# A change to a kernel

A Trainium2 kernel in raw Bass. Each change is traced through the code before it is run; then its result is given, and at the end why.

## The inputs

From the reference program:

~~~python
kernel_name = 'mk_sandwich_d1_jaxref_r8_be3f50'
~~~

The reference program's inputs, by name, type and shape:

~~~text
L0_attn_x: float32 [8, 1024, 128]
L0_attn_Wq: float32 [512, 128]
L0_attn_Wk: float32 [512, 128]
L0_attn_Wv: float32 [512, 128]
L0_attn_Wo: float32 [128, 512]
L0_ffn_router_prob: float32 [4, 256, 4]
L0_ffn_norm_w: float32 [128]
L0_ffn_norm_b: float32 [128]
L0_ffn_q_w: float32 [128, 128]
L0_ffn_q_b: float32 [128]
L0_ffn_k_w: float32 [128, 128]
L0_ffn_k_b: float32 [128]
L0_ffn_v_w: float32 [128, 128]
L0_ffn_v_b: float32 [128]
L0_ffn_o_w: float32 [128, 128]
L0_ffn_o_b: float32 [128]
~~~

## The kernel

This version passes the check below. Parts that the changes do not touch are left out, as marked.

~~~python
from contextlib import ExitStack
import concourse.bass as bass
from concourse import mybir
F32 = mybir.dt.float32
F32R = mybir.dt.float32r
BF16 = mybir.dt.bfloat16
ALU = mybir.AluOpType
ACT = mybir.ActivationFunctionType
AX_X = mybir.AxisListType.X
P = 128
B, T, E = 8, 1024, 128
H1, D1 = 8, 64
H2, D2 = 8, 16
EXPERTS = 4
NT = T // P
QT = 512
PAIRS, GROUPS = H1 // 2, H2 // 4
SCALE1, SCALE2 = D1 ** -0.5, E ** -0.5
EPS = 1e-5
NB, NP = 6, 6
NG = 3
UP, UG = 20, 64
SEL = 96
BIGNEG = -3.0e38
def width(t):
    return E >> (t * P // (T // EXPERTS))
def causal_units(qt):
    k = qt * 4
    return [[(kb, 0, 0)] for kb in range(k + 1)] + [[(k + 1, P, 0)], [(k + 2, 2 * P, 0), (k + 3, 3 * P, 2 * P)]]
UNITS1 = [(qt, blocks, h) for qt in range(2) for blocks in causal_units(qt) for h in range(2)]
assert len(UNITS1) == UP
QT0_UNITS = sum(qt == 0 for qt, _, _ in UNITS1)
def unit_width(blocks):
    kb, q0, c0 = blocks[-1]
    return c0 + QT - q0
def staged(jobs, ahead):
    out = [("stage", j) for j in jobs[:ahead]]
    for n, j in enumerate(jobs):
        out += [j] + [("stage", k) for k in jobs[n + ahead:n + ahead + 1]]
    return out
def merged(a, b):
    out, k = [], 0
    for n, j in enumerate(a):
        out.append(j)
        while k * len(a) < len(b) * (n + 1):
            out.append(b[k])
            k += 1
    return out
def prep_pair(p):
    stacks = staged([("stk1", p, h, w, c) for h in range(2) for w in "qk" for c in range(2)], NG)
    maxima = [[("max1", p, h, qb, c) for qb in range(NT) for c in range(2) if c == 0 or qb >= 4]
              + [("dg1", p, h, 0)] for h in range(2)]
    cut = stacks.index(("stk1", p, 0, "k", 1)) + 1
    return stacks[:cut] + merged(maxima[0], stacks[cut:]) + merged(maxima[1], rotate(p + 1))
def rotate(p):
    return [("qk", p, t2) for t2 in range(4)] if p < PAIRS else []
def prep_group(g):
    stacks = staged([("stk2", g, h, w, c) for h in range(4) for w in "qk" for c in range(2)], 4)
    cuts = [stacks.index(("stk2", g, h, "k", 1)) + 1 for h in range(4)]
    jobs = stacks[:cuts[0]]
    for h in range(4):
        maxima = [("max2", g, h, qb, c) for qb in range(NT) for c in range(2)]
        for n, k in enumerate({2: [0, 1], 3: [2]}.get(h, [])):
            maxima[9 * n:9 * n] = [("dg2", g, k)]
            maxima[9 * n + 4:9 * n + 4] = [("inj2", g, k, 0)]
            maxima[9 * n + 6:9 * n + 6] = [("inj2", g, k, 1)]
        jobs += merged(maxima, stacks[cuts[h]:cuts[h + 1]] if h < 3 else []) + [("neg2", g, h)]
    return jobs + [("dg2", g, 3), ("inj2", g, 3, 0), ("inj2", g, 3, 1)]
def norm_in_halves(n):
    return [(k, n, c) for k in ("stats", "norm") for c in range(2)]
TAKE_IN = norm_in_halves("x") + [("y0T", c) for c in range(2)]
VALUES = [("V", t) for t in range(NT)]
PROJECT = [("oproj", c) for c in range(2)] + norm_in_halves("proj")
MIDDLE = ([("x1", c) for c in range(2)] + norm_in_halves("y") + norm_in_halves("xn")
          + [("xnT", c) for c in range(2)] + [("proj2", t) for t in range(NT)])
TRANSPOSE_OUT = [("o2T", c, g) for c in range(2) for g in range(2)]
FINISH = ([("aoT", c) for c in range(2)] + [("resid", c) for c in range(2)] + [("fproj", c) for c in range(2)]
          + norm_in_halves("f") + [("add", c) for c in range(2)])
STORE = [("store", c) for c in range(2)]
COST = {"stage": 0.05, "qk": 2.0, "stk1": 1.0, "stk2": 0.8, "max1": 0.6, "max2": 0.6, "dg1": 0.9, "dg2": 1.3, "neg2": 0.4,
        "inj2": 0.8, "sum1": 0.9, "recip": 0.9, "repeat": 1.0, "scale": 0.7, "stats": 1.2, "norm": 0.8, "oproj": 3.6, "V": 0.9,
        "proj2": 0.7, "o2T": 0.8, "aoT": 0.5, "y0T": 0.5, "xnT": 0.5, "resid": 1.6, "fproj": 1.0, "add": 0.6,
        "x1": 0.6, "store": 0.0, "loadA": 0.0, "loadB": 0.0}
def beside(side, jobs, first, slots):
    total, spent = sum(COST[j[0]] for j in jobs), 0.0
    for j in jobs:
        side.setdefault(first + min(slots - 1, int(spent * slots / total)), []).append(j)
        spent += COST[j[0]]
def divide(p, qt):
    return [("sum1", p, qt)] + [("recip", p, qt, n) for n in range(2)] + [("repeat", p, qt), ("scale", p, qt)]
def causal_phase(finish, middle):
    side = {}
    for p in range(PAIRS):
        for h in range(2):
            side.setdefault(UP * p + 1, []).append(("dg1", p, h, 1))
        if p:
            beside(side, divide(p - 1, 1), UP * p + 3, QT0_UNITS - 2)
    if finish:
        beside(side, TRANSPOSE_OUT + [("loadB",), ("loadA",)] + FINISH + STORE, 1, UP)
    else:
        side.setdefault(0, [])[:0] = [("loadB",), ("loadA",)] if middle else [("loadA",)]
    if middle:
        beside(side, MIDDLE, UP + 4, 2 * UP - 6)
    for p in range(PAIRS):
        beside(side, divide(p, 0), UP * p + QT0_UNITS + 3, UP - QT0_UNITS - 3)
        beside(side, prep_pair(p + 1) if p + 1 < PAIRS else prep_group(0) if middle else [], UP * p, UP)
    items = []
    assert all(j[0] != "dg2" for u in range(UP * (PAIRS - 1) + QT0_UNITS - 1) for j in side.get(u, []))
    for u in range(UP * PAIRS):
        items.append(("unit1", u))
        if u % 2 and u >= 3:
            items.append(("pv1", u - 3))
        items += side.get(u, [])
    return items + [("pv1", UP * PAIRS - 2)]
def routed_phase(causal_before):
    side = {}
    if causal_before:
        beside(side, divide(PAIRS - 1, 1), 0, 5)
        beside(side, TAKE_IN, 5, UG // 2)
    beside(side, prep_group(1), 0, UG)
    if causal_before:
        beside(side, rotate(0), UG - 8, 8)
        beside(side, VALUES + PROJECT, UG, UG - 4)
        beside(side, prep_pair(0), UG, UG)
    side.setdefault(UG - 2, []).append(("oev", 0, 0))
    side.setdefault(UG + 2, []).append(("oev", 0, 1))
    side.setdefault(2 * UG - 2, []).append(("oev", 1, 0))
    items = []
    for u in range(UG * GROUPS):
        items.append(("unit2", u))
        if u % 4 == 1 and u >= 5:
            items.append(("pv2", u - 5))
        items += side.get(u, [])
    return items + [("pv2", UG * GROUPS - 4), ("oev", 1, 1)]
PHASES = {
    "first": [("x1_free",), ("loadA",)] + TAKE_IN + rotate(0) + VALUES + prep_pair(0),
    "causal0": causal_phase(False, False),
    "second": divide(PAIRS - 1, 1) + PROJECT + TAKE_IN + rotate(0) + VALUES + prep_pair(0),
    "causal1": causal_phase(False, True),
    "routed0": routed_phase(True),
    "causal": causal_phase(True, True),
    "routed": routed_phase(True),
    "last": TRANSPOSE_OUT + [("loadB",)] + FINISH + STORE + MIDDLE + prep_group(0),
    "routed_last": routed_phase(False) + TRANSPOSE_OUT + FINISH + STORE,
}
LINKS = {"stats": 3, "dg1": 2, "neg2": 1, "o2T": 1, "resid": 1}
ACT_FREES = ("y0T", "V", "xnT", "aoT", "oproj", "stk1", "stk2", "sum1", "repeat", "inj2")
PE_JOBS = ("qk", "max1", "max2", "proj2", "o2T", "fproj") + ACT_FREES
def key1(item):
    return item[0] == "stk1" and item[3] == "k"
def act_frees(item):
    return item[0] in ACT_FREES and not key1(item)
def increments(item):
    k = item[0]
    if k == "unit1":
        qt, blocks, _ = UNITS1[item[1] % UP]
        adds = {0: 0, 1: 2 - qt}.get(blocks[0][0], len(blocks))
        return {"s_ready": 1, "exp_done": 1, **({"sum_done": adds} if adds else {})}
    if k == "unit2":
        return {"s_ready": 1, "exp_done": 1}
    if k in ("pv1", "pv2"):
        return {"pv_done": 2 if k == "pv1" else 4}
    if k in ("loadA", "loadB"):
        return {"xa_loaded" if k == "loadA" else "xb_loaded": 16}
    if k == "x1_free":
        return {"out_stored": 16}
    if k == "store":
        return {"out_stored": 16}
    if k == "oev":
        return {"evac_done": 1}
    if k == "stage":
        return {"stage_done": 1, **({} if key1(item[1]) else {"low_done": 1})}
    out = {}
    if k in PE_JOBS:
        out["m_ready"] = 1
    if k in ACT_FREES:
        out["evac_done"] = 1
    if not act_frees(item):
        out["vec_done"] = 1
    if k == "qk":
        out["rope_done"] = 1
    if k == "stats":
        out["pow_done"] = 1
    links = LINKS.get(k, 0) if k != "dg1" or item[3] == 0 else 0
    if links:
        out["link"] = links
    return out
SEMS = ("s_ready", "exp_done", "sum_done", "pv_done", "m_ready", "evac_done", "vec_done", "rope_done",
        "link", "xa_loaded", "xb_loaded", "out_stored", "stage_done", "pow_done", "low_done")
TOTAL = {n: {s: sum(increments(i).get(s, 0) for i in items) for s in SEMS} for n, items in PHASES.items()}
AFTER = {}
for _n, _items in PHASES.items():
    _c = dict.fromkeys(SEMS, 0)
    for _i in _items:
        for _s, _k in increments(_i).items():
            _c[_s] += _k
            AFTER[_n, _s, _i] = _c[_s]
class Count:
    def __init__(self, phase, before, loop=None):
        self.phase, self.before, self.loop = phase, before, loop
    def plus(self, sem, k):
        v = sum(TOTAL[n][sem] for n in self.before) + k
        if self.loop is not None:
            v = self.loop * (TOTAL["causal"][sem] + TOTAL["routed"][sem]) + v
        return v
    def start(self, sem):
        return self.plus(sem, 0)
    def after(self, sem, item):
        return self.plus(sem, AFTER.get((self.phase, sem, item), 0))
    def known(self, sem, item):
        return (self.phase, sem, item) in AFTER
BANKED = {n: [i for i in items if i[0] in PE_JOBS + ("unit1", "unit2")] for n, items in PHASES.items()}
BANK_AT = {n: {i: k for k, i in enumerate(items)} for n, items in BANKED.items()}
STACKS = {n: [i for i in items if i[0] in ("stk1", "stk2")] for n, items in PHASES.items()}
ROPES = {n: [i for i in items if i[0] == "qk"] for n, items in PHASES.items()}
def causal_routed_kernel(nc, x, wqk, wv, wo, w2, ow, bias2, o_b, norm_w, norm_b, rope_c, rope_s,
                         ident_in, mask_in, out):
    with ExitStack() as ctx:
        def sb(name, shape, dt=F32):
            return ctx.enter_context(nc.sbuf_tensor(name, shape, dt))
        def bank(name):
            return ctx.enter_context(nc.psum_tensor(name, [P, QT], F32))
        wqk_sb = sb("wqk_sb", [P, PAIRS, 4 * D1])
        wv_sb = sb("wv_sb", [P, H1 * D1])
        wo_sb = sb("wo_sb", [P, PAIRS, E])
        w2_sb = sb("w2_sb", [P, 3 * E])
        ow_sb = sb("ow_sb", [P, E])
# ... lines 228 to 248 left out
        stk = sb("stk", [P, 2, 8, T], F32R)
        stage2 = sb("stage2", [P, 2, 2, 4, P])
        qk2 = sb("qk2", [P, NT, 2, H2, D2])
        v2 = sb("v2", [P, NT, H2, 2 * D2])
        probs = sb("probs", [P, NP, QT])
        ot = sb("ot", [P, PAIRS, T])
        attn = ot[:, PAIRS - 1].rearrange("p (t e) -> p t e", t=NT)
        dg = sb("dg", [P, 4, QT], F32R)
        acc = sb("acc", [P, 2, 2, QT])
        mx = sb("mx", [P, 2, NT, 2])
        mx2 = sb("mx2", [P, 2, NT, 2])
        m8 = sb("m8", [P, 2, NT])
        m8n = sb("m8n", [P, 2, NT])
        m2n = sb("m2n", [P, 4, NT])
        st = sb("st", [P, NT, 6])
        sums = sb("sums", [P, NT, 2])
        diff = sb("diff", [P, NT])
        diff2 = sb("diff2", [P, NT])
        mean = sb("mean", [P, 2, NT])
        vpart = sb("vpart", [P, NT])
        zero = sb("zero", [P, 1])
        var = sb("var", [P, NT])
        rstd = sb("rstd", [P, 2, NT])
        neghalf = sb("neghalf", [P, NT])
        rz = sb("rz", [P, 4, 4])
        ring = [bank(f"ring{n}") for n in range(NB)]
        O = [bank(f"attn{n}") for n in range(2)]
        sems = {n: ctx.enter_context(nc.semaphore(n)) for n in SEMS}
        s_ready, exp_done, sum_done, pv_done = (sems[n] for n in SEMS[:4])
        m_ready, evac_done, vec_done, rope_done = (sems[n] for n in SEMS[4:8])
        link, xa_loaded, xb_loaded, out_stored, stage_done, pow_done, low_done = (sems[n] for n in SEMS[8:])
        w_loaded = ctx.enter_context(nc.semaphore("w_loaded"))
        const_done = ctx.enter_context(nc.semaphore("const_done"))
        vec_consts = ctx.enter_context(nc.semaphore("vec_consts"))
        def pair_ops(p, h):
            s = stk[:, p % 2]
            return s[:, 3 * h], s[:, 3 * h + 1], s[:, 3 * h + 2]
        def group_ops(g, h):
            s = stk[:, g % 2]
            return s[:, h], s[:, 4 + h]
        def bank_of(c, item):
            return ring[BANK_AT[c.phase][item] % NB]
        def stage_tile(c, item):
            if item[0] == "stk2":
                return stage2[:, "qk".index(item[3]), item[4]]
            return stage[:, STACKS[c.phase].index(item) % NG]
        WEIGHTS = 12
        def run(eng, phase):
            done = []
            for name, b1, b2 in (("first", 0, None), ("causal0", 0, None), ("second", 1, None),
                                 ("causal1", 1, 0), ("routed0", 1, 0)):
                phase(Count(name, list(done)), b1, b2)
                done.append(name)
            with eng.Fori(2, B) as i:
                before = list(done)
                phase(Count("causal", before, i - 2), i, i - 1)
                phase(Count("routed", before + ["causal"], i - 2), i, i - 1)
            done += ["causal", "routed"] * (B - 2)
            for name in ("last", "routed_last"):
                phase(Count(name, list(done)), None, B - 1)
                done.append(name)
            return done
        block = ctx.enter_context(nc.Block())
        @block.sync
        def _(sp):
            sp.dma_start(ident[:], ident_in).then_inc(out_stored, 16)
            for dst, src in ((wv_sb, wv), (w2_sb, w2), (ow_sb, ow)):
                sp.dma_start(dst[:], src).then_inc(w_loaded, 16)
            sp.dma_start(stage[:, 0, 0, :], mask_in).then_inc(w_loaded, 16)
            sp.dma_start(wqk_sb[:], wqk.rearrange("e (p n) -> e p n", p=PAIRS)).then_inc(w_loaded, 16)
            sp.dma_start(wo_sb[:], wo.rearrange("(p r) n -> r p n", r=P)).then_inc(w_loaded, 16)
            sp.dma_start(cos_sb[:], rope_c.rearrange("(t p) d -> p t d", p=P)).then_inc(w_loaded, 16)
            sp.dma_start(sin_sb[:], rope_s.rearrange("(t p) d -> p t d", p=P)).then_inc(w_loaded, 16)
            for dst, src in ((bias2_bc, bias2), (ob_bc, o_b)):
                sp.dma_start(dst[:], src.partition_broadcast(P)).then_inc(w_loaded, 16)
            for n, src in enumerate((norm_w, norm_b)):
                sp.dma_start(norm_wb[:, n:n + 1], src.unsqueeze(1)).then_inc(w_loaded, 16)
            xv = x.rearrange("(b t p) e -> b p t e", b=B, p=P)
            ov = out.rearrange("(b t p) e -> b p t e", b=B, p=P)
            def phase(c, b1, b2):
                for item in PHASES[c.phase]:
                    if item[0] in ("loadA", "loadB"):
                        sp.wait_ge(m_ready, c.after("m_ready", TRANSPOSE_OUT[-1]))
                    if item[0] == "loadA":
                        b = 0 if c.phase == "first" else (b1 + 1) % B
                        sp.dma_start(xa[:], xv[b]).then_inc(xa_loaded, 16)
                    if item[0] == "loadB":
                        sp.dma_start(xb[:], xv[b2]).then_inc(xb_loaded, 16)
                    if item[0] == "store":
                        half = item[1]
                        b = b2 if c.phase == "routed_last" else b2 - 1
                        sp.wait_ge(vec_done, c.after("vec_done", ("add", half)))
                        sp.dma_start(ov[b][:, 4 * half:4 * half + 4], x1[:, 4 * half:4 * half + 4, :])\
                            .then_inc(out_stored, 16)
            done = run(sp, phase)
            sp.wait_ge(out_stored, sum(TOTAL[n]["out_stored"] for n in done))
        @block.tensor
        def _(pe):
            mm = nc.tensor.matmul
            def transpose4(dst, src_of):
                for t in range(4):
                    last = nc.tensor.transpose(dst[:, t * P:(t + 1) * P], src_of(t), ident[:])
                return last
            def free_bank(c, item):
                n = BANK_AT[c.phase][item]
                if n >= NB:
                    old = BANKED[c.phase][n - NB]
                    if old[0] in ("unit1", "unit2"):
                        pe.wait_ge(exp_done, c.after("exp_done", old))
                    elif act_frees(old):
                        pe.wait_ge(evac_done, c.after("evac_done", old))
                    else:
                        pe.wait_ge(vec_done, c.after("vec_done", old))
                return ring[n % NB]
            def unit1(c, item):
                u = item[1]
                p, (qt, blocks, h) = u // UP, UNITS1[u % UP]
                s = free_bank(c, item)
                q_op, k_hi, k_lo = pair_ops(p, h)
                pe.wait_ge(vec_done, c.after("vec_done", ("dg1", p, h, qt)))
                for kb, q0, c0 in blocks:
                    n = QT - q0
                    ks = slice(kb * P, (kb + 1) * P)
                    qs = slice(qt * QT + q0, (qt + 1) * QT)
                    diagonal = kb >= 4 * qt
                    mm(s[:, c0:c0 + n], k_hi[:, ks], q_op[:, qs], start=True, stop=False)
                    mm(s[:, c0:c0 + n], k_lo[:, ks], q_op[:, qs], start=False, stop=False)
                    last = mm(s[:, c0:c0 + n], ones_r[:], dg[:, 2 * h + qt, q0:], start=False, stop=True)
                    if diagonal:
                        last = mm(s[:, c0:c0 + P], identb[:], maskt[:], start=False, stop=True,
                                  skip_group_check=True)
                last.then_inc(s_ready, 1)
            def pv1(c, item):
                u0 = item[1]
                p, (qt, blocks, _) = u0 // UP, UNITS1[u0 % UP]
                pe.wait_ge(exp_done, c.after("exp_done", ("unit1", u0 + 1)))
                if blocks[0][0] == 0:
                    before = ("scale", p - 1, qt)
                    if c.known("vec_done", before):
                        pe.wait_ge(vec_done, c.after("vec_done", before))
                    else:
# ... lines 390 to 397 left out
            def unit2(c, item):
                u = item[1]
                g, kb, qt, h = u // UG, u % UG // 8, u % 8 // 4, u % 4
                s = free_bank(c, item)
                if kb == 0:
                    pe.wait_ge(evac_done, c.after("evac_done", ("inj2", g, h, 1)))
                q_op, k_op = group_ops(g, h)
                mm(s[:, :], k_op[:, kb * P:(kb + 1) * P], q_op[:, qt * QT:(qt + 1) * QT],
                   start=True, stop=True).then_inc(s_ready, 1)
            def pv2(c, item):
                u0 = item[1]
                g, kb, qt = u0 // UG, u0 % UG // 8, u0 % 8 // 4
                pe.wait_ge(exp_done, c.after("exp_done", ("unit2", u0 + 3)))
                if kb == 0 and not g and qt:
                    pe.wait_ge(vec_done, c.after("vec_done", ("scale", PAIRS - 1, 1)))
                if kb == 0 and g:
                    pe.wait_ge(evac_done, c.after("evac_done", ("oev", g - 1, qt)))
                for h in range(4):
# ... lines 416 to 419 left out
            def job(c, item):
# ... lines 421 to 429 left out
                if k == "qk":
                    _, p, t2 = item
                    if c.known("evac_done", ("y0T", 1)):
                        pe.wait_ge(evac_done, c.after("evac_done", ("y0T", 1)))
                    for j in range(2):
# ... lines 435 to 441 left out
                if k == "max1":
                    _, p, h, qb, half = item
                    q_op, k_hi, _ = pair_ops(p, h)
                    pe.wait_ge(vec_done, c.after("vec_done", ("stk1", p, h, "k", 1)))
                    end = min((qb + 1) * P, (half + 1) * QT)
                    w = end - half * QT
                    diagonal = end == (qb + 1) * P
                    last = mm(m[:, 0:w], q_op[:, qb * P:(qb + 1) * P], k_hi[:, half * QT:end],
                              start=True, stop=True)
                    if diagonal:
                        last = mm(m[:, w - P:w], maskt[:], identb[:], start=False, stop=True,
                                  skip_group_check=True)
                if k == "sum1":
                    _, p, qt = item
                    u = UP * p + (QT0_UNITS if qt == 0 else UP) - 1
                    pe.wait_ge(sum_done, c.after("sum_done", ("unit1", u)))
                    for n in range(4):
                        h, c0 = n // 2, n % 2 * QT // 2
# ... lines 460 to 476 left out
                if k == "inj2":
                    _, g, h, qt = item
                    pe.wait_ge(vec_done, c.after("vec_done", ("dg2", g, h)))
                    last = mm(m[:, :], sel_r[:], dg[:, 2 * qt, :], start=True, stop=True)
                if k == "oproj":
                    pe.wait_ge(vec_done, c.after("vec_done", ("scale", PAIRS - 1, 1)))
                    for t in range(4):
                        q0 = (4 * item[1] + t) * P
                        for p in range(PAIRS):
                            last = mm(m[:, t * P:(t + 1) * P], ot[:, p, q0:q0 + P], wo_sb[:, p, :],
                                      start=(p == 0), stop=(p == PAIRS - 1))
                if k == "xnT":
                    pe.wait_ge(vec_done, c.after("vec_done", ("norm", "xn", item[1])))
# ... lines 490 to 509 left out
                last.then_inc(m_ready, 1)
            def phase(c, b1, b2):
                pe.wait_ge(exp_done, c.start("exp_done"))
                pe.wait_ge(vec_done, c.start("vec_done"))
                pe.wait_ge(evac_done, c.start("evac_done"))
                for item in PHASES[c.phase]:
                    if item[0] == "unit1":
                        unit1(c, item)
                    elif item[0] == "unit2":
                        unit2(c, item)
                    elif item[0] == "pv1":
                        pv1(c, item)
                    elif item[0] == "pv2":
                        pv2(c, item)
                    elif item[0] in PE_JOBS:
                        job(c, item)
# ... lines 526 to 530 left out
        def wait_for_source(eng, c, item):
            _, b, h, w, half = item
            if item[0] == "stk1":
                eng.wait_ge(rope_done, c.after("rope_done", ("qk", b, 2 * half + 1)))
            else:
                eng.wait_ge(vec_done, c.after("vec_done", ("proj2", 4 * half + 3)))
# ... lines 537 to 550 left out
        def _(act):
            def unit(c, item):
                k, u = item
                w = QT if k == "unit2" else unit_width(UNITS1[u % UP][1])
                act.wait_ge(s_ready, c.after("s_ready", item))
                if u >= NP:
                    if k == "unit1":
                        act.wait_ge(pv_done, c.after("pv_done", ("pv1", (u - NP) // 2 * 2)))
                        first = UNITS1[(u - NP) % UP][1][0][0] == 0
                        act.wait_ge(sum_done, c.after("sum_done", ("unit1", u - NP + 2 * first)))
                    else:
                        act.wait_ge(pv_done, c.after("pv_done", ("pv2", (u - NP) // 4 * 4)))
                nc.scalar.activation(probs[:, u % NP, 0:w], bank_of(c, item)[:, 0:w], ACT.Exp,
                                     scale=SCALE1 if k == "unit1" else SCALE2).then_inc(exp_done, 1)
            def copy_to_stage(c, item):
                n = STACKS[c.phase].index(item[1])
                ahead = NG if item[1][0] == "stk1" else 4
                if n >= ahead:
                    act.wait_ge(m_ready, c.after("m_ready", STACKS[c.phase][n - ahead]))
                else:
                    act.wait_ge(m_ready, c.start("m_ready"))
                wait_for_source(act, c, item[1])
                src, hi, _ = staging(c, item[1])
                if key1(item[1]):
                    hi = stage_tile(c, item[1]).rearrange("p t (r d) -> p t r d", r=2)
                nc.scalar.copy(hi, src).then_inc(stage_done, 1)
            def job(c, item):
                k = item[0]
                if k == "oev":
                    _, g, qt = item
                    act.wait_ge(pv_done, c.after("pv_done", ("pv2", UG * g + UG - 8 + 4 * qt)))
                    if g == 0 and c.known("m_ready", ("y0T", 1)):
                        act.wait_ge(m_ready, c.after("m_ready", ("y0T", 1)))
                    if g == 1:
# ... lines 585 to 598 left out
                if k == "oproj":
                    dst = ot[:, PAIRS - 1, item[1] * QT:(item[1] + 1) * QT]
                if k in ("xnT", "aoT"):
                    dst = xnt[:, item[1] * QT:(item[1] + 1) * QT]
# ... lines 603 to 613 left out
                else:
                    nc.scalar.copy(dst, m[:, :]).then_inc(evac_done, 1)
            def phase(c, b1, b2):
                act.wait_ge(vec_done, c.start("vec_done"))
                act.wait_ge(pv_done, c.start("pv_done"))
                act.wait_ge(sum_done, c.start("sum_done"))
                for item in PHASES[c.phase]:
                    if item[0] in ("unit1", "unit2"):
                        unit(c, item)
                    elif item[0] == "stage":
                        copy_to_stage(c, item)
                    elif "evac_done" in increments(item):
                        job(c, item)
# ... lines 627 to 632 left out
        def _(pool):
            def unit1(c, item):
                u = item[1]
                p, (qt, blocks, h) = u // UP, UNITS1[u % UP]
                if blocks[0][0] == 0:
                    return
                pool.wait_ge(exp_done, c.after("exp_done", item))
                if blocks[0][0] == 1 and c.known("m_ready", ("sum1", p - 1, qt)):
                    pool.wait_ge(m_ready, c.after("m_ready", ("sum1", p - 1, qt)))
                a = acc[:, qt, h, :]
                if blocks[0][0] == 1:
                    first, src = probs[:, (u - 2) % NP, :], probs[:, u % NP, :]
                    q0 = blocks[0][1]
                    if q0:
                        nc.gpsimd.tensor_tensor(a[:, 0:q0], first[:, 0:q0], zero[:].to_broadcast([P, q0]), ALU.add)\
                            .then_inc(sum_done, 1)
                    nc.gpsimd.tensor_tensor(a[:, q0:], first[:, q0:], src[:, 0:QT - q0], ALU.add).then_inc(sum_done, 1)
                    return
                for n, (kb, q0, c0) in enumerate(blocks):
                    if n:
                        pool.wait_ge(sum_done, c.plus("sum_done", AFTER[c.phase, "sum_done", item] - 1))
                    else:
                        pool.wait_ge(sum_done, c.after("sum_done", ("unit1", u - 2)))
                    nc.gpsimd.tensor_tensor(a[:, q0:], a[:, q0:], probs[:, u % NP, c0:c0 + QT - q0], ALU.add)\
                        .then_inc(sum_done, 1)
            def qk(c, item):
                _, p, t2 = item
                pool.wait_ge(vec_done, c.after("vec_done", item))
                r = rq[:, 2 * t2:2 * t2 + 2].rearrange("p t h d -> p (t h d)")
                s = rtmp[:].rearrange("p t h d -> p (t h d)")
                nc.gpsimd.tensor_tensor(r, r, s, ALU.add).then_inc(rope_done, 1)
            def low_part(c, item):
                pool.wait_ge(stage_done, c.after("stage_done", item))
                wait_for_source(pool, c, item[1])
                src, hi, lo = staging(c, item[1])
                nc.gpsimd.tensor_tensor(lo, src, hi.bitcast(F32), ALU.subtract).then_inc(low_done, 1)
            def power(c, item):
                _, n, half = item
                tiles = slice(4 * half, 4 * half + 4)
                pool.wait_ge(vec_done, c.after("vec_done", item))
                nc.gpsimd.tensor_tensor(rstd[:, int(n != "y"), tiles], var[:, tiles], neghalf[:, tiles], ALU.pow)\
                    .then_inc(pow_done, 1)
            def phase(c, b1, b2):
                pool.wait_ge(m_ready, c.start("m_ready"))
                for item in PHASES[c.phase]:
                    if item[0] == "unit1":
                        unit1(c, item)
                    elif item[0] == "qk":
                        qk(c, item)
                    elif item[0] == "stats":
                        power(c, item)
                    elif item[0] == "stage" and not key1(item[1]):
                        low_part(c, item)
            nc.gpsimd.memset(ones_r[:].bitcast(F32), 1.0).then_inc(const_done, 1)
# ... lines 687 to 696 left out
        @block.vector
        def _(dve):
            V = nc.vector
            class Chain:
                def __init__(self, c, item):
                    self.c, self.item, self.n = c, item, 0
                def wait(self):
                    self.n += 1
                    all_links = increments(self.item)["link"]
                    at = AFTER[self.c.phase, "link", self.item] - all_links + self.n
                    dve.wait_ge(link, self.c.plus("link", at))
            def tiles_of(n):
                buffers = {"x": (xa, xa), "proj": (attn, attn), "y": (x1, xn), "xn": (xn, xn), "f": (xn, xn)}
                src, dst = buffers[n]
                return lambda t: src[:, t, :], lambda t: dst[:, t, :]
            def stats(c, ch, n, half):
                a = 4 * half
                ts = slice(a, a + 4)
                for t in range(a, a + 4):
                    last = V.bn_stats(st[:, t, :], tiles_of(n)[0](t))
                last.then_inc(link, 1)
                ch.wait()
                V.tensor_tensor(sums[:, ts, :], st[:, ts, 1:3], st[:, ts, 4:6], ALU.add)
                V.tensor_tensor(diff[:, ts], st[:, ts, 1], st[:, ts, 4], ALU.subtract).then_inc(link, 1)
                ch.wait()
                V.tensor_scalar(mean[:, int(n != "y"), ts], sums[:, ts, 0], 0.5, None, ALU.mult)
                V.tensor_scalar(vpart[:, ts], sums[:, ts, 1], 1.0 / E, EPS, ALU.mult, ALU.add)
                V.tensor_tensor(diff2[:, ts], diff[:, ts], diff[:, ts], ALU.mult).then_inc(link, 1)
                ch.wait()
                return V.scalar_tensor_tensor(out=var[:, ts], in0=diff2[:, ts], scalar=0.25, in1=vpart[:, ts],
                                              op0=ALU.mult, op1=ALU.add)
            def normalise(n, half):
                src, dst = tiles_of(n)
                for t in range(4 * half, 4 * half + 4):
                    last = V.tensor_scalar(dst(t), src(t), mean[:, int(n != "y"), t:t + 1],
                                           rstd[:, int(n != "y"), t:t + 1], ALU.subtract, ALU.mult)
                return last
            def job(c, item):
                k = item[0]
                ch = Chain(c, item)
                m = None
                if k in PE_JOBS:
                    m = bank_of(c, item)
                    dve.wait_ge(m_ready, c.after("m_ready", item))
                if k not in ("max1", "max2"):
                    dve.wait_ge(vec_done, c.plus("vec_done", AFTER[c.phase, "vec_done", item] - 1))
                if k == "stats":
                    _, n, half = item
                    if n == "x":
                        dve.wait_ge(xa_loaded, c.start("xa_loaded") if c.phase != "first" else 16)
                    if n == "proj":
                        dve.wait_ge(evac_done, c.after("evac_done", ("oproj", half)))
                    last = stats(c, ch, n, half)
                if k == "norm":
                    _, n, half = item
                    dve.wait_ge(pow_done, c.after("pow_done", ("stats", n, half)))
                    last = normalise(n, half)
                if k == "qk":
                    _, p, t2 = item
                    n = ROPES[c.phase].index(item)
                    if n:
                        dve.wait_ge(rope_done, c.after("rope_done", ROPES[c.phase][n - 1]))
                    mv4 = m[:, :].rearrange("p (t h d) -> p t h d", t=2, h=4)
                    s = rtmp[:]
                    hd = D1 // 2
                    ts = slice(2 * t2, 2 * t2 + 2)
                    cosb = cos_sb[:, ts, :].unsqueeze(2).to_broadcast([P, 2, 8, hd])
                    V.tensor_tensor(rq[:, ts].rearrange("p t h (x d) -> p t (h x) d", x=2),
                                    m[:, :].rearrange("p (t h d) -> p t h d", t=2, h=8), cosb, ALU.mult)
                    for lo, hi in ((0, hd), (hd, 0)):
                        sinb = sin_sb[:, ts, lo:lo + hd].unsqueeze(2).to_broadcast([P, 2, 4, hd])
                        last = V.tensor_tensor(s[:, :, :, lo:lo + hd], mv4[:, :, :, hi:hi + hd], sinb, ALU.mult)
                if k == "stk1":
                    _, p, h, _, half = item
                    dve.wait_ge(evac_done, c.after("evac_done", item))
                    _, hi, lo = pair_ops(p, h)
                    cs = slice(half * QT, (half + 1) * QT)
                    last = V.tensor_tensor(lo[:, cs], m[:, :], hi[:, cs].bitcast(F32), ALU.subtract)
                if k == "max1":
                    _, p, h, qb, half = item
                    w = min((qb + 1) * P, (half + 1) * QT) - half * QT
                    last = V.tensor_reduce(mx[:, h, qb, half:half + 1], m[:, 0:w], AX_X, ALU.max)
                if k == "max2":
                    _, g, h, qb, half = item
                    last = V.tensor_reduce(mx2[:, h % 2, qb, half:half + 1], m[:, :], AX_X, ALU.max)
                if k == "dg1":
                    _, p, h, qt = item
                    if qt == 0:
                        dve.wait_ge(vec_done, c.after("vec_done", ("max1", p, h, NT - 1, 1)))
                        V.tensor_reduce(m8[:, h, :], mx[:, h], AX_X, ALU.max).then_inc(link, 1)
                        ch.wait()
                        V.tensor_scalar(m8n[:, h, :], m8[:, h, :], -1.0, None, ALU.mult).then_inc(link, 1)
                        ch.wait()
                        if c.known("s_ready", ("unit1", UP * p - UP + QT0_UNITS - 1)):
                            dve.wait_ge(s_ready, c.after("s_ready", ("unit1", UP * p - UP + QT0_UNITS - 1)))
                    else:
                        dve.wait_ge(s_ready, c.after("s_ready", ("unit1", UP * p - 1)))
                    last = V.tensor_tensor(
                        dg[:, 2 * h + qt, :].rearrange("p (t q) -> p t q", t=4),
                        ident[:].unsqueeze(1).to_broadcast([P, 4, P]),
                        m8n[:, h, 4 * qt:4 * qt + 4].unsqueeze(2).to_broadcast([P, 4, P]), ALU.mult)
                if k == "neg2":
                    _, g, h = item
                    dve.wait_ge(vec_done, c.after("vec_done", ("max2", g, h, NT - 1, 1)))
                    V.tensor_reduce(m8[:, 0, :], mx2[:, h % 2], AX_X, ALU.max).then_inc(link, 1)
                    ch.wait()
                    last = V.tensor_scalar(m2n[:, h, :], m8[:, 0, :], -1.0, None, ALU.mult)
                if k == "dg2":
                    _, g, h = item
                    if h:
                        dve.wait_ge(m_ready, c.after("m_ready", ("inj2", g, h - 1, 1)))
                    u = ("unit1", UP * (PAIRS - 1) + QT0_UNITS - 1)
                    if c.known("s_ready", u):
                        dve.wait_ge(s_ready, c.after("s_ready", u))
                    for qt in range(2):
                        last = V.tensor_tensor(
                            dg[:, 2 * qt, :].rearrange("p (t q) -> p t q", t=4),
                            ident[:].unsqueeze(1).to_broadcast([P, 4, P]),
                            m2n[:, h, 4 * qt:4 * qt + 4].unsqueeze(2).to_broadcast([P, 4, P]), ALU.mult)
                if k == "recip":
                    _, p, qt, n = item
                    dve.wait_ge(evac_done, c.after("evac_done", ("sum1", p, qt)))
                    o = ot[:, p, qt * QT + n * P:qt * QT + (n + 1) * P]
                    last = V.reciprocal(o, o)
                if k == "scale":
                    _, p, qt = item
                    dve.wait_ge(evac_done, c.after("evac_done", ("repeat", p, qt)))
                    dve.wait_ge(pv_done, c.after("pv_done", ("pv1", UP * p + (QT0_UNITS if qt == 0 else UP) - 2)))
                    o = ot[:, p, qt * QT:(qt + 1) * QT]
                    last = V.tensor_tensor(o, O[qt][:, :], o, ALU.mult)
                if k == "x1":
                    half = item[1]
                    ts = slice(4 * half, 4 * half + 4)
                    dve.wait_ge(out_stored, c.after("out_stored", STORE[-1]))
                    dve.wait_ge(xb_loaded, c.after("xb_loaded", ("loadB",)))
                    last = V.tensor_tensor(x1[:, ts, :], attn[:, ts, :], xb[:, ts, :], ALU.add)
                if k == "proj2":
                    t = item[1]
                    V.tensor_tensor(qk2[:, t].rearrange("p w h d -> p (w h d)"), m[:, 0:2 * E],
                                    bias2_bc[:, 0:2 * E], ALU.add)
                    last = V.tensor_tensor(v2[:, t, :, 0:D2], m[:, 2 * E:3 * E].rearrange("p (h d) -> p h d", d=D2),
                                           bias2_bc[:, 2 * E:3 * E].rearrange("p (h d) -> p h d", d=D2), ALU.add)
                if k == "o2T":
                    _, half, g = item
# ... lines 841 to 846 left out
                if k in ("resid", "fproj"):
                    half = item[1]
                    pairs = [(t, width(t)) for t in (4 * half, 4 * half + 2)]
                if k == "resid":
                    dve.wait_ge(m_ready, c.after("m_ready", ("aoT", half)))
                    normalise("y", half).then_inc(link, 1)
                    ch.wait()
                    for t, w in pairs:
                        y = xn[:, t:t + 2, 0:w]
                        last = V.tensor_tensor(y, y, ob_bc[:, 0:w].unsqueeze(1).to_broadcast([P, 2, w]), ALU.add)
                if k == "fproj":
                    for t, w in pairs:
                        y = xn[:, t:t + 2, 0:w]
                        mt = m[:, t % 4 * P:(t % 4 + 2) * P].rearrange("p (t e) -> p t e", t=2)[:, :, 0:w]
# ... lines 861 to 865 left out
                last.then_inc(vec_done, 1)
            def phase(c, b1, b2):
                for item in PHASES[c.phase]:
                    if "vec_done" in increments(item):
                        job(c, item)
            dve.wait_ge(w_loaded, 16 * WEIGHTS)
            dve.wait_ge(out_stored, 16)
            V.memset(mx[:], BIGNEG).then_inc(vec_consts, 1)
            V.tensor_copy(maskt[:], stage[:, 0, 0, :]).then_inc(vec_consts, 1)
            V.tensor_copy(identb[:], ident[:]).then_inc(vec_consts, 1)
            dve.wait_ge(vec_consts, 3)
            dve.wait_ge(const_done, 9)
            run(dve, phase)
def _constants(np):
    inv = (np.float32(1.0) / np.float32(10000.0) ** (np.arange(0, D1, 2, dtype=np.float32) / np.float32(D1)))
    ang = np.arange(T, dtype=np.float32)[:, None] * inv[None, :].astype(np.float32)
    cos, sin = np.cos(ang).astype(np.float32), np.sin(ang).astype(np.float32)
    return {
        "rope_c": cos, "rope_s": np.concatenate([-sin, sin], 1),
        "ident": np.eye(P, dtype=np.float32),
        "mask": np.tril(np.full((P, P), -1e30, np.float32), -1),
    }
def kernel(**inputs):
    import numpy as np
    import concourse.bacc as _bacc
    from concourse.bass_utils import run_bass_kernel_spmd as _run
    a = {k: np.asarray(v) for k, v in inputs.items()}
    wq, wk = a["L0_attn_Wq"].T, a["L0_attn_Wk"].T
    hp = 2 * D1
    wqk = np.concatenate([w[:, p * hp:(p + 1) * hp] for p in range(PAIRS) for w in (wq, wk)], axis=1)
    k = _constants(np)
    arrays = {
# ... lines 898 to 902 left out
    }
    arrays = {n: np.ascontiguousarray(v) for n, v in arrays.items()}
    nc = _bacc.Bacc("TRN2", target_bir_lowering=False, num_devices=1)
    args = [nc.dram_tensor(f"{n}_dram", v.shape, mybir.dt.from_np(v.dtype), kind="ExternalInput").ap()
            for n, v in arrays.items()]
    out = nc.dram_tensor("out_dram", (B * T, E), F32, kind="ExternalOutput").ap()
    causal_routed_kernel(nc, *args, out)
    r = _run(nc, [{f"{n}_dram": v for n, v in arrays.items()}], core_ids=[0])
    return r.results[0]["out_dram"].reshape(B, T, E)
~~~

## The check

Each version is built for the chip and then run in the instruction-level simulator with its race detector on. The run must end, and the outputs must be finite and agree with the reference within bounds. A version can fail by a data race, a semaphore race, a deadlock, NaN or inf, wrong values, a read of memory that it has not written, or a refusal by the build. The simulator fills memory that was never written with NaN and refuses most reads of bytes that still belong to an earlier tile.

## Change 1, to the kernel above

~~~diff
--- before.py
+++ after.py
@@ -99,13 +99,20 @@
         beside(side, TRANSPOSE_OUT + [("loadB",), ("loadA",)] + FINISH + STORE, 1, UP)
     else:
         side.setdefault(0, [])[:0] = [("loadB",), ("loadA",)] if middle else [("loadA",)]
+    if not middle:
+        beside(side, TAKE_IN, UP * (PAIRS - 1), 5)
+        beside(side, rotate(0), UP * (PAIRS - 1) + 5, 3)
     if middle:
         beside(side, MIDDLE, UP + 4, 2 * UP - 6)
     for p in range(PAIRS):
         beside(side, divide(p, 0), UP * p + QT0_UNITS + 3, UP - QT0_UNITS - 3)
-        beside(side, prep_pair(p + 1) if p + 1 < PAIRS else prep_group(0) if middle else [], UP * p, UP)
+        if p + 1 < PAIRS or middle:
+            beside(side, prep_pair(p + 1) if p + 1 < PAIRS else prep_group(0), UP * p, UP)
+        else:
+            beside(side, prep_pair(0), UP * p + 8, UP - 8)
     items = []
-    assert all(j[0] != "dg2" for u in range(UP * (PAIRS - 1) + QT0_UNITS - 1) for j in side.get(u, []))
+    assert all(j[0] != "dg2" and j[:2] != ("dg1", 0) for u in range(UP * (PAIRS - 1), UP * (PAIRS - 1) + QT0_UNITS - 1)
+               for j in side.get(u, []))
     for u in range(UP * PAIRS):
         items.append(("unit1", u))
         if u % 2 and u >= 3:
@@ -135,7 +142,7 @@
 PHASES = {
     "first": [("x1_free",), ("loadA",)] + TAKE_IN + rotate(0) + VALUES + prep_pair(0),
     "causal0": causal_phase(False, False),
-    "second": divide(PAIRS - 1, 1) + PROJECT + TAKE_IN + rotate(0) + VALUES + prep_pair(0),
+    "second": VALUES + divide(PAIRS - 1, 1) + PROJECT,
     "causal1": causal_phase(False, True),
     "routed0": routed_phase(True),
     "causal": causal_phase(True, True),
@@ -743,7 +750,7 @@
                 if k == "stats":
                     _, n, half = item
                     if n == "x":
-                        dve.wait_ge(xa_loaded, c.start("xa_loaded") if c.phase != "first" else 16)
+                        dve.wait_ge(xa_loaded, c.after("xa_loaded", ("loadA",)))
                     if n == "proj":
                         dve.wait_ge(evac_done, c.after("evac_done", ("oproj", half)))
                     last = stats(c, ch, n, half)
@@ -787,8 +794,9 @@
                         ch.wait()
                         V.tensor_scalar(m8n[:, h, :], m8[:, h, :], -1.0, None, ALU.mult).then_inc(link, 1)
                         ch.wait()
-                        if c.known("s_ready", ("unit1", UP * p - UP + QT0_UNITS - 1)):
-                            dve.wait_ge(s_ready, c.after("s_ready", ("unit1", UP * p - UP + QT0_UNITS - 1)))
+                        u = UP * ((p - 1) % PAIRS) + QT0_UNITS - 1
+                        if c.phase != "first":
+                            dve.wait_ge(s_ready, c.after("s_ready", ("unit1", u)))
                     else:
                         dve.wait_ge(s_ready, c.after("s_ready", ("unit1", UP * p - 1)))
                     last = V.tensor_tensor(
~~~

### Trace

1. The diff, hunk by hunk.
 - `causal_phase`: with `middle` false (only causal0), `TAKE_IN` goes to slots 60–64 and `rotate(0)` to 65–67. `prep_pair(0)` goes to slots 68–79. The assert now also bars `("dg1", 0, ...)` from slots 60–64. Touched, among others: xa, stats, rq/rtmp, stk half 0, mx, m8n, dg, ring banks, and counts of vec_done, m_ready, evac_done, rope_done, stage_done, low_done.
 - `PHASES["second"]`: becomes `VALUES + divide(3, 1) + PROJECT`; the take-in, rotation and preparation are removed from it.
 - `stats`, n == "x": the xa_loaded wait becomes `c.after("xa_loaded", ("loadA",))`.
 - `dg1`, qt == 0: the s_ready wait uses `(p - 1) % PAIRS` and is skipped only in "first".

2. Sizes for causal0. `causal_units(0)` has 3 entries and `causal_units(1)` has 7. Times two heads, that gives 6 + 14 = 20 = UP, so QT0_UNITS = 6. Pair 3 is units 60–79. The assert covers slots 60–64, and `prep_pair(0)` starts at 68. The appended `("dg1", 3, h, 1)` in slot 61 has the prefix ("dg1", 3). The assert holds, and every new item kind has a COST entry, so the Python tables build.

3. The xa_loaded wait. In "first", loadA is the first DMA on that semaphore, so `after` gives 16, the old constant. In causal0, loadA sits in slot 0 and the stats come from slot 60, so `after` gives 32. In routed phases `loadA` is not an item, so the default 0 gives the phase start, as before. This closes.

4. The dg1 wait. In "first" there is no wait, and before there was none either because the unit was unknown. In causal0 with p = 0, u = 20·3 + 5 = 65, which is emitted on PE before slot 68. For p ≥ 1 the unit is the same as before. In routed phases ("unit1", 65) is unknown and the default is the phase start, which asks for nothing new. The DVE side of this line closes.

5. The more general matter is how counts are looked up. `AFTER` is keyed by (phase, sem, item), and `after` returns `AFTER.get((self.phase, sem, item), 0)`. An item absent from a phase therefore means "already done before this phase". An item present means its count within this phase, wherever it stands. Moving `prep_pair(0)` into causal0 makes its items present there. Which waits in causal0 name pair-0 items but mean those of "first"?

6. PE `unit1` is printed in full: `pe.wait_ge(vec_done, c.after("vec_done", ("dg1", p, h, qt)))`. For unit 0 of causal0, p = 0, qt = 0, h = 0, so the item is ("dg1", 0, 0, 0). Before the change, causal0 held only ("dg1", 0, h, 1) and the preparations of pairs 1–3, so the lookup gave the phase start. Now `prep_pair(0)` includes ("dg1", 0, 0, 0) through `maxima`, in slots 68 or later. The lookup now returns the count after that late item.

7. Numbers for vec_done. "first" adds stats 2 + norm 2, `rotate(0)` 4, four k `stk1`, 24 `max1` (12 per head), two `dg1`, and `rotate(1)` 4. That is 42 at the start of causal0. Within causal0, before ("dg1", 0, 0, 0), there are the preparations of pairs 1 and 2 (34 each) and of pair 3 (30, since `rotate(4)` is empty), plus eight `dg1` with qt = 1. The target is thus above 42 + 106 = 148, with the divides, the take-in and part of `prep_pair(0)` on top.

8. Can vec_done reach that value while PE stands at unit 0? Only DVE's `last.then_inc(vec_done, 1)` raises it in these phases. The DVE list of causal0 includes k `stk1` items, `max1` and `qk`, each behind `dve.wait_ge(m_ready, c.after("m_ready", item))`. m_ready comes from PE's `last.then_inc(m_ready, 1)` in `job`. In the PE loop over `PHASES[c.phase]`, ("unit1", 0) is the first item, so no causal0 job matmul is issued. DVE can at most run the two `("dg1", 0, h, 1)` (start-level s_ready wait), which gives 44 if its order lets it get there. 44 is far below 148.

9. Is there another increment or a way round? The wait is an ordinary instruction ahead of the matmuls on the same engine's stream, and nothing later on PE is issued past it. ACT waits for s_ready of unit 0 in its own `unit`, and Pool waits for exp_done in turn. The "first" phase does complete: its list is unchanged and its waits have the same values. So PE waits for DVE's dg1 of batch 1, which waits for PE matmuls behind unit 0. This is a cycle on every schedule.

10. A second place of the same kind. `prep_pair(0)` ends with `rotate(1)`, so ("qk", 1, t2) is now in causal0 too, late. `wait_for_source` for the early `stk1` items of pair 1 uses `rope_done` after ("qk", 1, 2·half + 1), which formerly fell back to the phase start. ACT's `copy_to_stage` for pair 1 in slots 0–19 therefore waits for a rotation in slots 68–79, which depends on PE jobs. This would block as well, even were unit 0 released.

11. Remaining places, briefly. Removing `TAKE_IN`, `rotate(0)` and `prep_pair(0)` from "second" leaves causal1 with no pair-0 dg1 of its own, so its lookup falls to the phase start, and causal1 is consistent. In causal0, `stk1` of pair 0 writes stk[:, 0], which pair 2 used. The reuse is a question of PE progress, and part of the code (`staging`, the rest of `pv1`) is left out. It is never reached.

12. Could anything show sooner? Before the stall, causal0 issues the xa load, as before, with its m_ready wait falling to the phase start. The `dg1` of qt = 1 writes dg slots 1 and 3 under the same waits as earlier. No new access runs before PE halts, and no operand form is new, so neither a build refusal nor a race comes first on the printed lines.

13. Forecast: the certain fault is PE's wait in unit 0 of causal0 for a vec_done count above 148 that DVE cannot produce. The `rope_done` wait of pair 1 is a second certain stall behind it. The run is expected to stop in deadlock early in causal0.

Verdict before the run: it deadlocks (chance of passing: 2 in 100).

### Result

The version deadlocked.

~~~text
DeadlockException: Deadlock detected!
simulate(): machine quiescent with 41 timeline(s) still parked — deadlock:
  core 0 I-13697: parked on SemWait { wait: SyncWait { sync_type: semaphore, id: 112, ant_name: Some("stage_done"), wait_mode: sem_ge_imm, wait_value: Some(9), wait_reg: None }, receive_overhead_ns: 8 }
  core 0 I-15620: parked on SemWait { wait: SyncWait { sync_type: semaphore, id: 104, ant_name: Some("m_ready"), wait_mode: sem_ge_imm, wait_value: Some(53), wait_reg: None }, receive_overhead_ns: 11 }
  core 0 I-344: parked on SemWait { wait: SyncWait { sync_type: semaphore, id: 106, ant_name: Some("vec_done"), wait_mode: sem_ge_imm, wait_value: Some(193), wait_reg: None }, receive_overhead_ns: 29 }
~~~

## Trying a fix

Steps 6 to 9 found this stall: the `vec_done` wait for 193 is `unit1`'s on `("dg1", 0, 0, 0)`, PE's first in causal0. Of the others, `m_ready` 53 fits DVE's first key `stk1`, `stage_done` 9 Pool's first `low_part`. Step 10's wait, and `qk`'s on `("y0T", 1)`, need mending too.

~~~diff
--- before.py
+++ after.py
@@ -373,5 +373,6 @@
                 s = free_bank(c, item)
                 q_op, k_hi, k_lo = pair_ops(p, h)
-                pe.wait_ge(vec_done, c.after("vec_done", ("dg1", p, h, qt)))
+                if p or qt:
+                    pe.wait_ge(vec_done, c.after("vec_done", ("dg1", p, h, qt)))
                 for kb, q0, c0 in blocks:
                     n = QT - q0
@@ -437,5 +438,5 @@
                 if k == "qk":
                     _, p, t2 = item
-                    if c.known("evac_done", ("y0T", 1)):
+                    if p == 0 and c.known("evac_done", ("y0T", 1)):
                         pe.wait_ge(evac_done, c.after("evac_done", ("y0T", 1)))
                     for j in range(2):
@@ -539,5 +540,6 @@
             _, b, h, w, half = item
             if item[0] == "stk1":
-                eng.wait_ge(rope_done, c.after("rope_done", ("qk", b, 2 * half + 1)))
+                rotated = c.start("rope_done") if b == 1 else c.after("rope_done", ("qk", b, 2 * half + 1))
+                eng.wait_ge(rope_done, rotated)
             else:
                 eng.wait_ge(vec_done, c.after("vec_done", ("proj2", 4 * half + 3)))
~~~

Pair 0 at `qt` 0 rests on PE's phase-start waits, pair 1's sources on the phase-start `rope_done`, and only `("qk", 0, t2)` waits for `y0T`; `("qk", 1, t2)` follows it on PE. The printed waits in causal0 then all point backwards. Reuse of `rq`, `stk` and `dg` follows PE order. The left-out guards in `pv1` and `job` may still name a duplicated item, which is the main risk; otherwise a pass is expected. Chance of passing: 84 in 100.

The patched version passed the check.

The patched version passed in the simulator; it was not run on a chip. That bears out the three edits together, not each alone. The patch cures the fault: `TAKE_IN`, `rotate(0)` and `prep_pair(0)` stay in causal0, and no wait is added. Pair 0 at `qt` 0 and pair 1's sources rest on phase-start waits, as in the passing kernel. The printed lines show no other place to mend.

## Why change 1 failed

`after` looks an item up inside its own phase and falls back to the phase start when it is absent. Before the change that absence protected unit 0 of causal0, because `prep_pair(0)` stood only in other phases. The change makes the same name mean the next batch's item. A chip would hang too: the cycle is in the code's waits, and the Trainium skill's page "Debugging Trainium Hangs" names unsatisfiable semaphore waits as a usual cause.

The trace in hindsight. Steps 6 to 9 decided it. The bound "above 148" in step 7 holds.

Step 9 is false in "Pool waits for exp_done in turn": Pool's `unit1` returns when `blocks[0][0] == 0`, so unit 0 gives it no wait, and Pool goes on to `low_part`.

The doubt in step 8, "44 if its order lets it get there", is likely settled: the first k `stk1` of pair 1 stands in slot 1 behind both `dg1`.

The second fault of step 10 was not run alone; the patched version mends it in `wait_for_source`. Step 10 is loose in "ends with `rotate(1)`": `merged` spreads those items among the maxima of head 1, and the last item is ("dg1", 0, 1, 0). They still fall after slot 67, so its argument stands.

The trace missed a third place. With ("y0T", 1) now in slots 60–64 of causal0, the `c.known` test in PE's `qk` turns true for the rotations of pairs 2 and 3, which stand earlier, so PE would wait there for a transpose behind them on its own stream. No run showed it alone; the patched version limits that wait to p = 0.

Step 11 is false in "no pair-0 dg1 of its own": causal1 holds ("dg1", 0, h, 1) in slot 1. Only the qt = 0 items are absent, as they were before the change, so the lookup for unit 0 does fall to the phase start. Step 11 left slot reuse to left-out lines; the patched version passed with them unchanged.

To carry over. When jobs for the next batch move into a phase whose waits are looked up by item name, check every earlier wait in that phase that names the same item and relied on its absence, whether to mean the phase start or to skip the wait.
